# A change to a kernel

A Trainium2 kernel in raw Bass. Each change is traced through the code before it is run; then its result is given, and at the end why.

## The inputs

The reference program's inputs, by name, type and shape:

~~~text
x: float32 [1, 512, 1024]
ctx_2048: float32 [1, 8192, 1024]
mask_BxSxS2_ff0: float32 [1, 512, 8192]
L0_xattn_Wq: float32 [1024, 1024]
L0_xattn_bq: float32 [1024]
L0_xattn_Wk: float32 [1024, 1024]
L0_xattn_bk: float32 [1024]
L0_xattn_Wv: float32 [1024, 1024]
L0_xattn_bv: float32 [1024]
L0_attn_Wq: float32 [1024, 1024]
L0_attn_Wk: float32 [1024, 256]
L0_attn_Wv: float32 [1024, 256]
L0_attn_Wproj: float32 [1024, 1024]
L0_attn_q_gain: float32 [16]
L0_attn_q_A: float32 [1024, 16]
L0_attn_q_B: float32 [16, 1024]
L0_attn_k_A: float32 [1024, 16]
L0_attn_k_B: float32 [16, 256]
L0_attn_v_A: float32 [1024, 16]
L0_attn_v_B: float32 [16, 256]
L0_attn_p_A: float32 [1024, 16]
L0_attn_p_B: float32 [16, 1024]
L0_ffn_router_weight: float32 [16, 1024]
L0_ffn_e_bias: float32 [16]
L0_ffn_w_up: float32 [16, 1024, 512]
L0_ffn_w_down: float32 [16, 512, 1024]
L0_ffn_shared_up: float32 [1024, 2048]
L0_ffn_shared_down: float32 [2048, 1024]
~~~

## The kernel

This version passes the check below. Parts that the changes do not touch are left out, as marked.

~~~python
from contextlib import ExitStack
import numpy as np
import concourse.bass as bass
from concourse import mybir
F32 = mybir.dt.float32
F32R = mybir.dt.float32r
I32 = mybir.dt.int32
ALU = mybir.AluOpType
ACT = mybir.ActivationFunctionType
AX = mybir.AxisListType
P = 128
T = 512
D = 1024
TB = T // P
DB = D // P
W = 512
LN_EPS = 1e-5
def f32(ap):
    return ap.bitcast(F32)
# ... lines 20 to 25 left out
class Memory:
# ... lines 27 to 30 left out
    def psum(self, name, shape, dt=F32, stack=None):
        return (stack or self.stack).enter_context(self.nc.psum_tensor(name, shape, dt))
    def sem(self, name):
        return self.stack.enter_context(self.nc.semaphore(name))
def make_identity(pool, ident, done):
    pool.memset(ident[:, :], 0.0).then_inc(done, 1)
    pool.wait_ge(done, 1)
    pool.affine_select(out=ident[:, :], in_=ident[:, :], compare_op=ALU.not_equal, fill=1.0,
                       base=0, pattern=[[-1, P]], channel_multiplier=1).then_inc(done, 1)
class LayerNorm:
    def __init__(self, m):
        self.bn_done = m.sem("ln_bn_done")
        self.aggr_done = m.sem("ln_aggr_done")
        self.eps_done = m.sem("ln_eps_done")
        self.rstd_done = m.sem("ln_rstd_done")
        self.xn_done = m.sem("ln_xn_done")
    def stats(self, dve, turn, x, stats, mean_var, tb):
        n = TB * turn + tb
        for h in range(2):
            dve.bn_stats(stats[:, tb, h, :], x[:, tb, h * W:(h + 1) * W]).then_inc(self.bn_done, 1)
        dve.wait_ge(self.bn_done, 2 * n + 2)
        dve.bn_aggr(mean_var[:, tb, :], stats[:, tb, :, :]).then_inc(self.aggr_done, 1)
    def rstd(self, pool, turn, mean_var, rstd, consts, tb):
        n = TB * turn + tb
        pool.wait_ge(self.aggr_done, n + 1)
        pool.tensor_tensor(rstd[:, tb:tb + 1], mean_var[:, tb, 1:2], consts[:, 0:1],
                           ALU.add).then_inc(self.eps_done, 1)
        pool.wait_ge(self.eps_done, n + 1)
        pool.tensor_tensor(rstd[:, tb:tb + 1], rstd[:, tb:tb + 1], consts[:, 1:2],
                           ALU.pow).then_inc(self.rstd_done, 1)
    def norm(self, dve, turn, x, xn, mean_var, rstd, tb):
        dve.wait_ge(self.rstd_done, TB * turn + tb + 1)
        dve.tensor_scalar(xn[:, tb, :], x[:, tb, :], mean_var[:, tb, 0:1],
                          rstd[:, tb:tb + 1], ALU.subtract, ALU.mult).then_inc(self.xn_done, 1)
def cross_projections(nc, m, ins, resid, QT, K, V, raw, at, kv_loaded, ident, ln):
    QT_hi, QT_lo = QT
    K_hi, K_lo = K
    V_hi, V_lo = V
    SCALE = 1.0 / float(np.sqrt(D))
    GROUPS = 6
    HALVES = 2 * GROUPS
# ... lines 72 to 77 stand in the diff
    w_hi_done, w_split, w_used = m.sem("a_w_hi"), m.sem("a_w_split"), m.sem("a_w_used")
    out_ready, biased, out_hi, out_lo = (m.sem("a_out_ready"), m.sem("a_biased"),
                                         m.sem("a_out_hi"), m.sem("a_out_lo"))
    with ExitStack() as stage:
        sb = lambda *a: m.sb(*a, stack=stage)
        stats = sb("a_stats", [P, TB, 2, 6])
        mean_var = sb("a_mean_var", [P, TB, 2])
        rstd = sb("a_rstd", [P, TB])
        consts = sb("a_consts", [P, 2])
        b_cols = sb("a_b_cols", [P, 2 * DB])
        bv_rows = at("a_bv_rows", [P, D], F32, "s_sb")
        tmp = at("a_tmp", [P, 2, W], F32, "s_sb", 4096)
        bank = m.psum("a_banks", [P, 8, W], stack=stage)
        xT_hi = V_hi[:, 1, :, :].rearrange("p b n -> p (b n)").rearrange("p (e t) -> p e t", t=T)
        xT_lo = V_lo[:, 1, :, :].rearrange("p b n -> p (b n)").rearrange("p (e t) -> p e t", t=T)
        def w_buf(t, w):
            return t[:, 1, 4 * (w % 2):4 * (w % 2) + 4, :]
# ... lines 95 to 150 stand in the diff
                                lhs = [x[:, e, i * P:(i + 1) * P] for x in (xT_hi, xT_lo)]
                                rhs = [w_buf(x, w)[:, j, :] for x in (K_hi, K_lo)]
                            mm = matmul_3pass(bank[:, 4 * (g % 2) + i, :], *lhs, *rhs,
# ... lines 154 to 159 stand in the diff
            def _(act):
                def weights_hi(w):
                    act.wait_ge(w_loaded[w % 2], 16 * (w // 2 + 1))
                    if w >= 2:
                        if w % 2 == 0:
                            act.wait_ge(w_used, w // 2)
                        else:
# ... lines 167 to 176 stand in the diff
                                   ACT.Copy).then_inc(xt_hi_done, 1)
                for g in range(GROUPS):
                    if 2 * g + 2 < HALVES:
                        weights_hi(2 * g + 2)
                    for o in range(4 * g, 4 * g + 4):
                        act.wait_ge(biased, o + 1)
                        act.activation(out_tile(o, True), tmp[:, o % 2, :], ACT.Copy).then_inc(out_hi, 1)
                    if 2 * g + 3 < HALVES:
                        weights_hi(2 * g + 3)
# ... lines 186 to 207 stand in the diff
                        weights_lo(2 * g + 2)
                    for o in range(4 * g, 4 * g + 4):
                        i = o % 4
                        dve.wait_ge(out_ready, o + 1)
                        if o >= 2:
# ... lines 213 to 225 stand in the diff
                                          ALU.subtract).then_inc(out_lo, 1)
                    if 2 * g + 3 < HALVES:
                        weights_lo(2 * g + 3)
H, HKV, HD = 16, 4, 64
GROUP = H // HKV
RANK = 16
RMS_EPS = float(np.finfo(np.float32).eps)
MASKED = -1e30
PAIRS = H // 2
UNITS = TB * PAIRS
PIECES = 3 * TB
CHUNKS = 16
STEPS = TB * CHUNKS
SPLITS = STEPS - TB
BODY = 2 * TB
Y_BANK, FILL_BANK = 4, 5
MINC = 2 * T // P
MAXC = (2 * T - 16) // P + 16
AB_SLOTS = (0, 1, 2, 3, 4, 5, 6, 8, 10, 11, 12, 13, 14, 15, 16, 17)
PIECE_SLOTS = {8: 7, 9: 18, 10: 20, 11: 28}
ROWS_SLOTS = {0: 24, 1: 40, 2: 56}
def attention(nc, m, ins, resid, QT, K, V, raw, s_sb, PT, at, kv_loaded, ident, y_dram, ln):
    QT_hi, QT_lo = QT
    K_hi, K_lo = K
    V_hi, V_lo = V
    PT_hi, PT_lo = PT
    names = """masked rowmax newmax stats_ready exp_done pt_ready pt_hi pt_lo pv_ready acc_done sum_done
        kv_hi kv_split recip zeros_done y_cleared scores_ready""".split()
    b = {n: m.sem("b_" + n) for n in names}
    mask_loaded = [m.sem(f"b_mask_loaded{i}") for i in range(4)]
    names = """tab_loaded consts_done causal_done ab_loaded p_loaded table_hi table_split
        xt_ready xt_hi xt_lo w_hi w_split group_done lr_ready lr_hi lr_lo
        out_ready piece_out ms_done rms_done gain_done gained normed cos_done sin_done
        rotated qk_ready qk_read v_step vss vnorm vn_done
        s_ready s_masked s_max s_exp pt_ready pt_act pt_dve y_ready recip_done y_done
        yv dot along y_out ab_ready ab_added add_done""".split()
    s = {n: m.sem("c_" + n) for n in names}
    with ExitStack() as stage:
        sb = lambda *a: m.sb(*a, stack=stage)
# ... lines 265 to 270 left out
        stats, mean_var = sb("c_stats", [P, TB, 2, 6]), sb("c_mean_var", [P, TB, 2])
        rstd, consts = sb("c_rstd", [P, TB]), sb("c_consts", [P, 3])
# ... lines 273 to 278 left out
        bank = m.psum("b_banks", [P, 8, W], stack=stage)
        S_ps, T_ps = bank[:, 0:2, :], bank[:, 2:4, :]
        zeros = at("c_zeros", [P, D], F32, "lr")
        lr_s, lr_lo = at("c_lr_s", [P, T], F32R, "lr"), at("c_lr_lo", [P, T], F32R, "lr", 2048)
        qT, y = at("c_qT", [P, PAIRS, T], F32, "QT_hi"), at("c_y", [P, TB, D], F32, "QT_lo")
        A_raw, A_hi, A_lo = (at("c_A_raw", [P, DB, P], F32, "QT_hi"), at("c_A_hi", [P, DB, P], F32R, "QT_hi", 4096),
                             at("c_A_lo", [P, DB, P], F32R, "QT_hi", 8192))
        B_raw = at("c_B_raw", [P, 3, W], F32, "QT_hi", 12288)
        B = at("c_B", [P, 3, 2, W], F32R, "QT_lo", 4096)
        B_m, B_s = B[:, :, 0, :], B[:, :, 1, :]
        p_s = at("c_p_s", [P, 2, D], F32R, "QT_lo", 4096)
        kT = at("c_kT", [P, HKV, T], F32, "V_hi1")
        lr_hi = at("c_lr_hi", [P, T], F32R, "V_hi1")
        v_sb, vn = at("c_v", [P, TB, HKV * HD], F32, "V_hi1", 8192), at("c_vn", [P, TB, HKV * HD], F32, "V_hi1", 12288)
        piece = at("c_piece", [P, 3, W], F32, "V_lo1")
        sq, cosp = at("c_sq", [P, 2, W], F32, "V_lo1", 6144), at("c_cosp", [P, 2, W], F32, "V_lo1", 10240)
        along = at("c_along", [P, 2, GROUP * HD], F32, "V_lo1", 14336)
        p_sb, pT_sb = at("c_probs", [P, 2, 2, W], F32, "s_sb"), at("c_PT", [P, 2, 2, W], F32, "PT")
        p_raw, p_hi = at("c_p_raw", [P, 2, D], F32, "s_sb"), at("c_p_hi", [P, 2, D], F32R, "PT")
        v_sq = at("c_v_sq", [P, TB * HKV * HD], F32, "PT")
        xT_hi, xT_lo = (x[:, 0, :, :].rearrange("p b n -> p (b n)").rearrange("p (e t) -> p e t", t=T)
                        for x in (V_hi, V_lo))
# ... lines 301 to 303 left out
        def split_tile(hi, u):
            par, q = (u // TB + 1) % 2, u % TB
            k, v = (K_hi, V_hi) if hi else (K_lo, V_lo)
# ... lines 307 to 309 left out
        def raw_tile(u):
            n = W if u % TB < 2 else D
            return raw[:, u % 2, :].rearrange("p (b n) -> p b n", n=n)
        def x_row(t):
            return raw[:, t // 2, (t % 2) * D:(t % 2 + 1) * D]
        def raw_loaded(eng, i, turn):
            eng.wait_ge(kv_loaded[i], 16 * (SPLITS // 2 + turn + 1))
        def w_piece(x, w):
            return x[:, (w // 2) % 2, 4 * (w % 2):4 * (w % 2) + 4, :]
        def w_raw(w):
            return raw[:, w % 2, :].rearrange("p (e n) -> p e n", n=W)
        def xt_tile(x, n):
            t, h = divmod(n % (2 * TB), 2)
# ... lines 323 to 341 left out
        def slot_read(eng, k):
            if k in AB_SLOTS:
                eng.wait_ge(s["ab_added"], AB_SLOTS.index(k) + 1)
                return True
            for j, at_slot in PIECE_SLOTS.items():
                if at_slot == k:
                    eng.wait_ge(s["qk_read"], j + 1)
                    return True
            for t, at_slot in ROWS_SLOTS.items():
                if at_slot == k:
                    eng.wait_ge(s["xt_lo"], 2 * TB + 2 * t + 1)
# ... lines 353 to 364 left out
        with nc.Block() as block:
            @block.sync
            def _(sp):
                def load(base, u):
                    sp.wait_ge(b["kv_split"], base + (u - 1))
                    sp.dma_start(raw[:, u % 2, :], ins["kv"][base + u]).then_inc(kv_loaded[u % 2], 16)
                with sp.Fori(1, SPLITS // 2) as it:
                    for u in range(2):
                        load(it * 2, u)
                def load_weights(w):
                    sp.dma_start(raw[:, w % 2, :], ins["attn_w"][w]).then_inc(kv_loaded[w % 2], 16)
                sp.wait_ge(b["kv_split"], SPLITS)
                load_weights(0)
                load_weights(1)
                for i in range(2):
                    sp.wait_ge(s["w_split"], i + 1)
                    sp.dma_start(raw[:, i, :].rearrange("p (t d) -> p t d", d=D),
                                 ins["x"][2 * i:2 * i + 2].rearrange("t p d -> p t d")).then_inc(kv_loaded[i], 16)
                sp.wait_ge(b["scores_ready"], STEPS)
                sp.dma_start(A_raw[:, :, :], ins["attn_A"]).then_inc(s["ab_loaded"], 16)
                sp.dma_start(B_raw[:, :, :], ins["attn_B"]).then_inc(s["ab_loaded"], 16)
                sp.wait_ge(s["xt_ready"], TB)
                load_weights(2)
                sp.wait_ge(s["xt_ready"], 2 * TB)
                load_weights(3)
                sp.dma_start(p_raw[0:3 * RANK, :, :], ins["attn_p"]).then_inc(s["p_loaded"], 16)
                for w in range(4, 10):
                    sp.wait_ge(s["w_split"], w - 1)
                    load_weights(w)
            @block.gpsimd
            def _(pool):
                for u in range(4):
                    pool.dma_start(s_sb[:, u, :], ins["mask"][u]).then_inc(mask_loaded[u], 16)
                pool.memset(zeros[:, :], 0.0).then_inc(b["zeros_done"], 1)
                pool.dma_start(cos[:, :, :], ins["cos"]).then_inc(s["tab_loaded"], 16)
                pool.dma_start(sin[:, :, :], ins["sin"]).then_inc(s["tab_loaded"], 16)
                pool.dma_start(gain[:, :], ins["gain"].to_broadcast([P, H])).then_inc(s["tab_loaded"], 16)
                pool.dma_start(stack_mask[:, :], ins["stack_mask"]).then_inc(s["tab_loaded"], 16)
                for i, c in enumerate((LN_EPS, -0.5, 0.5)):
                    pool.memset(consts[:, i:i + 1], c).then_inc(s["consts_done"], 1)
# ... lines 405 to 408 left out
                with pool.Fori(1, STEPS // 4) as it:
                    for u in range(4):
                        pool.wait_ge(b["pt_ready"], it * 4 + (u - 3))
                        pool.dma_start(s_sb[:, u, :], ins["mask"][it * 4 + u]).then_inc(mask_loaded[u], 16)
                pool.wait_ge(s["consts_done"], 3)
                for t in range(TB):
                    ln.rstd(pool, 1, mean_var, rstd, consts, t)
                pool.wait_ge(s["tab_loaded"], 64)
                def root(j):
# ... lines 418 to 422 left out
                    pool.tensor_tensor(ms[:, j % 3, 0:n], ms[:, j % 3, 0:n],
                                       consts[:, 1:2].to_broadcast([P, n]), ALU.pow).then_inc(s["rms_done"], 1)
                def turn_by_sin(j):
                    t, n = j % TB, heads(j)
                    pool.wait_ge(s["normed"], j + 1)
                    for k in range(2):
                        pool.tensor_tensor(half(sq, j, 2, k), half(piece, j, 3, 1 - k),
                                           sin[:, t, :].unsqueeze(1).to_broadcast([P, n, 32]),
                                           ALU.mult).then_inc(s["sin_done"], 1)
                def quarter(q):
                    t, g = divmod(q, HKV)
                    rows = along[:, q % 2, :].rearrange("p (a d) -> p a d", d=HD)
                    unit = vn[:, t, g * HD:(g + 1) * HD].unsqueeze(1).to_broadcast([P, GROUP, HD])
# ... lines 436 to 466 left out
            def _(pe):
# ... lines 468 to 479 left out
                def transpose(base, u, known):
                    pe.wait_ge(b["exp_done"], base + (u + 1))
                    if known >= 2:
                        pe.wait_ge(b["pt_lo"], base + (u - 1))
                    for k in range(4):
                        mm = pe.transpose(T_ps[:, u % 2, k * P:(k + 1) * P],
                                          s_sb[:, u % 4, k * P:(k + 1) * P], ident[:, :])
                    mm.then_inc(b["pt_ready"], 1)
# ... lines 488 to 509 left out
                def turn_x(t):
                    for h in range(2):
                        n = 2 * t + h
                        pe.wait_ge(ln.xn_done, TB + t + 1)
                        if n >= 2:
                            pe.wait_ge(s["xt_lo"], n - 1)
                        else:
                            pe.wait_ge(b["masked"], STEPS)
                        for i in range(4):
                            e = 4 * h + i
                            mm = pe.transpose(xt_bank(n)[:, i * P:(i + 1) * P], x_row(t)[:, e * P:(e + 1) * P],
                                              ident[:, :])
                        mm.then_inc(s["xt_ready"], 1)
# ... lines 523 to 529 left out
                def project(g, t, first, last, out):
                    rows = slice(t * P, (t + 1) * P)
                    for e in range(first, last):
                        pe.wait_ge(s["w_split"], 2 * g + e // 4 + 1)
# ... lines 534 to 537 left out
                def low_rank():
                    pe.wait_ge(s["table_split"], 1)
                    pe.wait_ge(s["xt_lo"], 2 * TB)
# ... lines 541 to 562 left out
                pe.wait_ge(s["xt_lo"], 2)
# ... lines 564 to 566 left out
                pe.wait_ge(s["xt_lo"], 4)
                project(0, 1, 0, DB, piece_bank(1))
                turn_x(3)
                pe.wait_ge(s["xt_lo"], 6)
# ... lines 571 to 651 left out
                def turn_y(t):
                    pe.wait_ge(s["y_out"], HKV * (t + 1))
                    for h in range(2):
# ... lines 655 to 663 left out
                        mm.then_inc(s["xt_ready"], 1)
# ... lines 665 to 694 left out
                def output(o, first, last):
                    t, c = divmod(o, 2)
                    if first == 0:
                        pe.wait_ge(s["xt_lo"], 2 * TB + 2 * t + 2)
# ... lines 699 to 720 left out
            def _(act):
# ... lines 722 to 725 left out
                def pt_hi(base, u, known):
# ... lines 727 to 729 left out
                    act.activation(PT_hi[:, u % 2, :], T_ps[:, u % 2, :], ACT.Copy).then_inc(b["pt_hi"], 1)
                def weights_hi(w):
                    raw_loaded(act, w % 2, w // 2 + (w >= 2))
                    if w < 4:
                        act.wait_ge(b["scores_ready"], STEPS if w >= 2 else SPLITS)
                    else:
                        act.wait_ge(s["group_done"], w // 2 - 1)
                    if w >= 6:
                        act.wait_ge(s["ab_added"], 4 * (w - 5))
                    act.activation(w_piece(K_hi, w), w_raw(w), ACT.Copy).then_inc(s["w_hi"], 1)
                def step(base, u, known):
# ... lines 741 to 749 left out
                    if known < SPLITS:
# ... lines 751 to 753 left out
                        act.activation(split_tile(True, u), raw_tile(u), ACT.Copy).then_inc(b["kv_hi"], 1)
# ... lines 755 to 757 left out
                def xt_hi(n):
                    act.wait_ge(s["xt_ready"], n + 1)
# ... lines 760 to 763 left out
                    act.activation(xt_tile(xT_hi, n), blocks(xt_bank(n)), ACT.Copy).then_inc(s["xt_hi"], 1)
# ... lines 765 to 782 left out
                def turned_piece(j):
# ... lines 784 to 787 left out
                    act.activation(dst, blocks(turn_bank(j)), ACT.Copy).then_inc(s["qk_read"], 1)
                def pt_act(u):
# ... lines 790 to 793 left out
                    act.activation(pT_sb[:, u % 2, 0, 0:n], bank[:, 0, 0:n], ACT.Copy).then_inc(s["pt_act"], 1)
# ... lines 795 to 811 left out
                act.activation(A_hi[:, :, :], A_raw[:, :, :], ACT.Copy).then_inc(s["table_hi"], 1)
                act.activation(B_m[:, :, :], B_raw[:, :, :], ACT.Copy).then_inc(s["table_hi"], 1)
# ... lines 814 to 818 left out
                act.activation(lr_hi[:, :], bank[:, 6, :], ACT.Copy).then_inc(s["lr_hi"], 1)
# ... lines 820 to 832 left out
                act.activation(p_hi[0:3 * RANK, :, :], p_raw[0:3 * RANK, :, :], ACT.Copy).then_inc(s["table_hi"], 1)
# ... lines 834 to 871 left out
            def _(dve):
                def pt_lo(base, u):
                    dve.wait_ge(b["pt_hi"], base + (u + 1))
                    dve.tensor_tensor(PT_lo[:, u % 2, :], T_ps[:, u % 2, :], f32(PT_hi[:, u % 2, :]),
                                      ALU.subtract).then_inc(b["pt_lo"], 1)
# ... lines 877 to 896 left out
                def weights_lo(w):
                    dve.wait_ge(s["w_hi"], w + 1)
                    dve.tensor_tensor(w_piece(K_lo, w), w_raw(w), f32(w_piece(K_hi, w)),
                                      ALU.subtract).then_inc(s["w_split"], 1)
# ... lines 901 to 910 left out
                def normalize(t):
                    dve.wait_ge(ln.rstd_done, TB + t + 1)
                    dve.tensor_scalar(x_row(t), resid[:, t, :], mean_var[:, t, 0:1], rstd[:, t:t + 1],
                                      ALU.subtract, ALU.mult).then_inc(ln.xn_done, 1)
                def step(base, u, known):
# ... lines 916 to 925 left out
                    else:
# ... lines 927 to 932 left out
                        dve.tensor_tensor(change[:, qb:qb + 1], now, before,
                                          ALU.subtract).then_inc(b["stats_ready"], 1)
# ... lines 935 to 937 left out
                    if known < SPLITS:
                        dve.wait_ge(b["kv_hi"], base + (u + 1))
                        dve.tensor_tensor(split_tile(False, u), raw_tile(u), f32(split_tile(True, u)),
                                          ALU.subtract).then_inc(b["kv_split"], 1)
# ... lines 942 to 957 left out
                def xt_lo(n):
                    dve.wait_ge(s["xt_hi"], n + 1)
                    dve.tensor_tensor(xt_tile(xT_lo, n), blocks(xt_bank(n)), f32(xt_tile(xT_hi, n)),
                                      ALU.subtract).then_inc(s["xt_lo"], 1)
# ... lines 962 to 1038 left out
                def take_along(q):
# ... lines 1040 to 1042 left out
                    dve.tensor_tensor(y[:, t, cols], y[:, t, cols], along[:, q % 2, :],
                                      ALU.subtract).then_inc(s["y_out"], 1)
# ... lines 1045 to 1065 left out
                dve.tensor_tensor(A_lo[:, :, :], A_raw[:, :, :], f32(A_hi[:, :, :]),
                                  ALU.subtract).then_inc(s["table_split"], 1)
# ... lines 1068 to 1082 left out
                dve.tensor_tensor(lr_lo[:, :], bank[:, 6, :], f32(lr_hi[:, :]), ALU.subtract).then_inc(s["lr_lo"], 1)
# ... lines 1084 to 1177 left out
def ffn(nc, m, ins, resid, ident, xn_dram, y_dram, ln, out):
# ... lines 1179 to 1184 left out
    s = {n: m.sem("d_" + n) for n in names}
    rows_loaded = [m.sem(f"d_rows{t}") for t in range(TB)]
    with ExitStack() as stage:
# ... lines 1188 to 1202 left out
        stats, mean_var = sb("d_stats", [P, TB, 2, 6]), sb("d_mean_var", [P, TB, 2])
        rstd, consts = sb("d_rstd", [P, TB]), sb("d_consts", [P, 2])
# ... lines 1205 to 1227 left out
        bank = m.psum("d_banks", [P, 8, W], stack=stage)
        H_BANK, A_BANK, X_BANK, Y_BANK = 2, 3, 4, 6
        lgt = bank[:, 7, :].rearrange("p (t n) -> p t n", n=P)
        before = bank[:, 6, 0:TB * E].rearrange("p (t e) -> p t e", e=E)
# ... lines 1232 to 1246 left out
        def shared_piece_free(eng, i, before_last=None):
            if 8 <= i < 12:
                eng.wait_ge(s["logits_ready"], 1)
            elif 12 <= i < 16:
                eng.wait_ge(s["unit_ready"], i - 11)
            elif 16 <= i < 20:
                eng.wait_ge(s["unit_ready"], 24)
            elif 20 <= i < 24:
                eng.wait_ge(s["unit_ready"], 24 + i - 19)
            elif 24 <= i < 28:
                eng.wait_ge(s["unit_ready"], 36)
            elif i >= 28:
                eng.wait_ge(s["e_used"], before_last * 8 + 12)
        def shared_split(eng, i):
            if 4 <= i < 8:
                eng.wait_ge(s["s_split_pool"], i - 3)
            else:
                eng.wait_ge(s["s_split"], i + 1 if i < 4 else i - 3)
        def unit_bank(n):
            return bank[:, n % 4 if n < 12 else n % 2, :]
        def unit_bank_free(eng, n):
            if n >= 4:
                b = n - 4 if n < 14 else n - 2
                if is_up(b):
                    eng.wait_ge(s["unit_relu"], ups_before(b + 1))
                else:
                    eng.wait_ge(s["unit_added"], downs_before(b + 1))
        def last_chunk(eng):
            eng.wait_ge(s["meta_done"], 1)
# ... lines 1276 to 1278 left out
        with nc.Block() as block:
            @block.sync
            def _(sp):
                def load_shared(i):
                    if i >= 2:
                        shared_split(sp, i - 2)
                    sp.dma_start(s_raw[:, i % 2, :], ins["shared_w"][i]).then_inc(s[f"s_loaded{i % 2}"], 16)
                def load_expert(k, j, what, e):
                    if not isinstance(k, int) or k >= EXPERT_RAW:
                        sp.wait_ge(s["e_split"], k - EXPERT_RAW + 1)
                        sp.sem_inc(s["sp_waited"], 1)
                    src = ins["w_up"][e][:, 2 * j:2 * j + 2, :] if what == "up" else ins["w_down"][e][:, j, :]
                    dst = wide(e_raw[:, j, :]) if what == "up" else e_raw[:, j, :]
                    sp.dma_start(dst, src).then_inc(s[f"e_loaded{j}"], 16)
# ... lines 1293 to 1304 left out
                sp.wait_ge(ln.xn_done, 3 * TB)
                sp.dma_start(xn_dram.rearrange("(t p) d -> p t d", p=P), xn[:, :, :]).then_inc(s["xn_stored"], 16)
# ... lines 1307 to 1309 left out
                sp.wait_ge(s["xn_stored"], 16)
                sp.wait_ge(s["xt_ready"], 2 * TB)
# ... lines 1312 to 1349 left out
            def _(pool):
# ... lines 1351 to 1356 left out
                pool.memset(consts[:, 0:1], LN_EPS).then_inc(s["consts_done"], 1)
                pool.memset(consts[:, 1:2], -0.5).then_inc(s["consts_done"], 1)
# ... lines 1359 to 1386 left out
                def shared_lo(i):
                    hi, lo = shared_place(i)
                    pool.wait_ge(s["s_hi"], i + 1)
                    pool.tensor_tensor(lo, s_raw[:, i % 2, :], f32(hi), ALU.subtract).then_inc(s["s_split_pool"], 1)
# ... lines 1391 to 1431 left out
            def _(pe):
# ... lines 1433 to 1498 left out
                for n in range(2 * TB):
                    t, h = divmod(n, 2)
                    pe.wait_ge(ln.xn_done, 2 * TB + t + 1)
                    if n >= 2:
                        pe.wait_ge(s["xt_lo_done"], n - 1)
# ... lines 1504 to 1506 left out
                    mm.then_inc(s["xt_ready"], 1)
                pe.wait_ge(s["xt_lo_done"], 2 * TB)
# ... lines 1509 to 1595 left out
            def _(act):
                def shared_hi(i, before_last=None):
                    act.wait_ge(s[f"s_loaded{i % 2}"], 16 * (i // 2 + 1))
                    shared_piece_free(act, i, before_last)
                    act.activation(shared_place(i)[0], s_raw[:, i % 2, :], ACT.Copy).then_inc(s["s_hi"], 1)
# ... lines 1601 to 1612 left out
                def expert_hi(k, turn, j, first):
# ... lines 1614 to 1618 left out
                    act.activation(e_hi[:, first + j, :], e_raw[:, j, :], ACT.Copy).then_inc(s["e_hi"], 1)
                def rows_hi(c):
                    for h in range(2):
                        act.wait_ge(s["tx_ready"], c * 2 + h + 1)
                        act.activation(xgT_hi[:, 4 * h:4 * h + 4, :], blocks(bank[:, X_BANK + h, :]),
                                       ACT.Copy).then_inc(s["tx_hi"], 1)
# ... lines 1625 to 1629 left out
                def a_hi(c):
                    act.wait_ge(s["ta_ready"], c + 1)
                    act.activation(eaT_hi[:, :, :], blocks(bank[:, A_BANK, :]), ACT.Copy).then_inc(s["ta_hi"], 1)
                def y(c, k_end):
# ... lines 1634 to 1636 left out
                    act.activation(wide(y_sb[:, :]), bank[:, Y_BANK:Y_BANK + 2, :], ACT.Copy).then_inc(s["y_done"], 1)
# ... lines 1638 to 1643 left out
                act.activation(rw_pair[:, :, 0:E], rw, ACT.Copy).then_inc(s["rw_hi_done"], 1)
                for n in range(2 * TB):
                    act.wait_ge(s["xt_ready"], n + 1)
                    act.activation(xt_tile(xT_hi, n), xt_bank(n), ACT.Copy).then_inc(s["xt_hi_done"], 1)
                shared_hi(2)
                act.wait_ge(s["logits_ready"], 1)
                act.activation(lT, bank[:, 6, :], ACT.Copy).then_inc(s["lg_read"], 1)
# ... lines 1651 to 1653 left out
                act.activation(lg_lo[:, :, :], lgt[:, :, 2 * E:3 * E], ACT.Copy).then_inc(s["lg_read"], 1)
# ... lines 1655 to 1738 left out
                for t in range(TB - 1):
                    act.wait_ge(s["add_done"], t + 1)
                    act.dma_start(out[t], resid[:, t, :]).then_inc(s["out_stored"], 16)
                for c in range(2):
                    act.wait_ge(s["unit_added"], 31 + c)
                    act.wait_ge(s["add_done"], TB)
                    act.dma_start(out[TB - 1][:, c * W:(c + 1) * W],
                                  resid[:, TB - 1, c * W:(c + 1) * W]).then_inc(s["out_stored"], 16)
                act.wait_ge(s["out_stored"], 16 * (TB + 1))
            @block.vector
            def _(dve):
# ... lines 1750 to 1754 left out
                def shared_lo(i):
                    hi, lo = shared_place(i)
                    dve.wait_ge(s["s_hi"], i + 1)
                    dve.tensor_tensor(lo, s_raw[:, i % 2, :], f32(hi), ALU.subtract).then_inc(s["s_split"], 1)
                def unit_lo(n):
# ... lines 1760 to 1762 left out
                    dve.tensor_tensor(aT_lo[:, i, :], a_u[:, :], f32(aT_hi[:, i, :]),
                                      ALU.subtract).then_inc(s["unit_lo"], 1)
# ... lines 1765 to 1771 left out
                def expert_lo(k, j, first):
                    dve.wait_ge(s["e_hi"], k + 1)
                    dve.tensor_tensor(e_lo[:, first + j, :], e_raw[:, j, :], f32(e_hi[:, first + j, :]),
                                      ALU.subtract).then_inc(s["e_split"], 1)
                def rows_lo(c):
                    for h in range(2):
                        dve.wait_ge(s["tx_hi"], c * 2 + h + 1)
                        part = slice(4 * h, 4 * h + 4)
                        dve.tensor_tensor(xgT_lo[:, part, :], blocks(bank[:, X_BANK + h, :]),
                                          f32(xgT_hi[:, part, :]), ALU.subtract).then_inc(s["tx_lo"], 1)
                def a_lo(c):
                    dve.wait_ge(s["ta_hi"], c + 1)
                    dve.tensor_tensor(eaT_lo[:, :, :], blocks(bank[:, A_BANK, :]), f32(eaT_hi[:, :, :]),
                                      ALU.subtract).then_inc(s["ta_lo"], 1)
# ... lines 1786 to 1852 left out
                def route_slots():
                    for k in range(TOPK):
                        step(dve.tensor_tensor(key, before, pick[k], ALU.mult))
                        step(dve.tensor_reduce(pos[:, k, :], key, AX.X, ALU.add))
                        step(dve.tensor_tensor(key, pick[k], first_slot[:, :].unsqueeze(1).to_broadcast(eshape),
# ... lines 1858 to 1862 left out
                    for n in range(1, T // P):
# ... lines 1864 to 1866 left out
                def route_lanes():
                    for i in range(TOPK * TB):
                        k, t = divmod(i, TB)
# ... lines 1870 to 1876 left out
                for t in range(TB):
                    ln.stats(dve, 2, resid, stats, mean_var, t)
                    if t >= 1:
                        ln.norm(dve, 2, resid, xn, mean_var, rstd, t - 1)
                ln.norm(dve, 2, resid, xn, mean_var, rstd, TB - 1)
                dve.wait_ge(s["rw_hi_done"], 1)
                dve.tensor_tensor(rw_pair[:, :, 2 * E:3 * E], rw, f32(rw_pair[:, :, 0:E]),
                                  ALU.subtract).then_inc(s["rw_split"], 1)
                for n in range(2 * TB):
                    dve.wait_ge(s["xt_hi_done"], n + 1)
                    dve.tensor_tensor(xt_tile(xT_lo, n), xt_bank(n), f32(xt_tile(xT_hi, n)),
                                      ALU.subtract).then_inc(s["xt_lo_done"], 1)
# ... lines 1889 to 1989 left out
                def add_rows(t):
                    dve.wait_ge(rows_loaded[t], 16 * TOPK)
                    for k in range(TOPK):
# ... lines 1993 to 1997 left out
                        op = dve.scalar_tensor_tensor(resid[:, t, :], rows[i], weights[:, k, t:t + 1],
                                                      resid[:, t, :], ALU.mult, ALU.add)
# ... lines 2000 to 2012 left out
def build(nc, ins, out):
    xn_dram = nc.dram_tensor("xn_dram", (T, D), F32, kind="Internal").ap()
    y_dram = nc.dram_tensor("y_dram", (MAXC * P, D), F32, kind="Internal").ap()
    with ExitStack() as stack:
        m = Memory(nc, stack)
        resid = m.sb("resid", [P, TB, D])
        ident = m.sb("ident", [P, P])
        ln = LayerNorm(m)
        with ExitStack() as stage:
            sizes = {"QT_hi": 16384, "QT_lo": 16384, "K_hi": 32768, "K_lo": 32768, "V_hi": 32768, "V_lo": 32768,
                     "raw": 16384, "s_sb": 8192, "PT": 8192, "lr": 4096}
# ... lines 2024 to 2026 left out
                starts[n], end = end, end + size
            starts["V_hi1"], starts["V_lo1"] = starts["V_hi"] + 16384, starts["V_lo"] + 16384
            def at(name, shape, dt, region, extra=0):
                return nc.alloc_sbuf_tensor_at(name, shape, dt, offset=starts[region] + extra)
            QT = [at(n, [P, DB, T], F32R, n) for n in ("QT_hi", "QT_lo")]
            K = [at(n, [P, 2, DB, W], F32R, n) for n in ("K_hi", "K_lo")]
            V = [at(n, [P, 2, 4, D], F32R, n) for n in ("V_hi", "V_lo")]
            raw = at("raw", [P, 2, 2048], F32, "raw")
            s_sb = at("b_scores", [P, 4, W], F32, "s_sb")
            PT = [at(n, [P, 2, W], F32R, "PT", i * 4096) for i, n in enumerate(("b_PT_hi", "b_PT_lo"))]
            kv_loaded = [m.sem(f"kv_loaded{i}") for i in range(2)]
            cross_projections(nc, m, ins, resid, QT, K, V, raw, at, kv_loaded, ident, ln)
            attention(nc, m, ins, resid, QT, K, V, raw, s_sb, PT, at, kv_loaded, ident, y_dram, ln)
        ffn(nc, m, ins, resid, ident, xn_dram, y_dram, ln, out)
def lay_out(a):
    f = np.float32
    c = np.ascontiguousarray
    col = lambda v: v.reshape(DB, P).T
    pieces = lambda w, cols: w.reshape(-1, 4, P, cols, W).transpose(3, 0, 2, 1, 4).reshape(-1, P, 4 * W)
    x, ctx = a["x"][0], a["ctx_2048"][0]
    past = ctx[:ctx.shape[0] - T]
    k = past.reshape(-1, T, 2, 4, P).transpose(0, 2, 4, 3, 1).reshape(-1, 2, P, 4 * W)
    v = past.reshape(-1, 2, 2, P, D).transpose(0, 1, 3, 2, 4).reshape(-1, 2, P, 2 * D)
    mask = a["mask_BxSxS2_ff0"][0].reshape(TB, P, -1, W).transpose(2, 0, 1, 3)
    att = lambda n: a["L0_attn_" + n]
    ffn = lambda n: a["L0_ffn_" + n]
    A, B, low_p = np.zeros((D, P), f), np.zeros((P, 3 * W), f), np.zeros((3 * RANK, 2, D), f)
    for i in range(3):
        A[:, 32 * i:32 * i + 16], A[:, 32 * i + 16:32 * i + 32] = att("k_A"), att("v_A")
        B[32 * i:32 * i + 16, 0:256], B[32 * i + 16:32 * i + 32, 256:512] = att("k_B"), att("v_B")
        low_p[16 * i:16 * i + 16, 0], low_p[16 * i:16 * i + 16, 1] = att("p_A").T, att("p_B")
    A[:, 96:112], A[:, 112:128] = att("q_A"), att("q_A")
    B[96:112, 512:], B[112:128, 512:] = att("q_B"), att("q_B")
    low = np.zeros((P, 5), f)
    low[64:96, 0] = low[32:64, 1] = low[112:128, 1] = low[16:32, 2] = low[32:48, 3] = -1.0
    low[96:112, 4] = 1.0
    up = ffn("shared_up").reshape(DB, P, 4, 4, P).transpose(2, 3, 1, 0, 4).reshape(4, 4, P, D)
    down = ffn("shared_down").reshape(4, 4, P, D)
    inv_freq = f(1.0) / f(10000.0) ** (np.arange(0, HD, 2, dtype=f) / f(HD))
    angle = (np.arange(T, dtype=f)[:, None] * inv_freq[None, :]).astype(np.float64)
# ... lines 2067 to 2073 stand in the diff
        "mask": c(np.concatenate([mask[-1:], mask[:-1]]).reshape(-1, P, W)),
        "attn_w": c(pieces(np.concatenate([att("Wk"), att("Wv"), att("Wq"), att("Wproj")], 1), 5)),
        "attn_A": c(A.reshape(DB, P, P).transpose(1, 0, 2)),
        "attn_B": c(B.reshape(P, 3, W)),
        "attn_p": low_p,
        "stack_mask": low,
        "cos": table(np.cos(angle)),
        "sin": table(np.sin(angle)),
        "gain": c(att("q_gain").reshape(1, H)),
        "shared_w": c(np.concatenate([up, down], 1).reshape(-1, P, D)),
        "router_w": c(ffn("router_weight").T.reshape(DB, P, E).transpose(1, 0, 2)),
        "e_bias": c(ffn("e_bias").reshape(1, E)),
        "iota": np.arange(P, dtype=f).reshape(1, P),
        "rank": np.arange(E, 0, -1, dtype=f).reshape(1, E),
        "tok_id": c(np.arange(T, dtype=f).reshape(TB, P).T),
        "w_up": c(ffn("w_up").reshape(E, DB, P, MI).transpose(0, 2, 1, 3)),
        "w_down": c(ffn("w_down").reshape(E, MI // P, P, D).transpose(0, 2, 1, 3)),
    }
def kernel(**inputs):
    import concourse.bacc as bacc
    from concourse.bass_utils import run_bass_kernel_spmd
    arrays = lay_out({n: np.asarray(v) for n, v in inputs.items()})
    nc = bacc.Bacc("TRN2", target_bir_lowering=False, num_devices=1, dynamic_dma_scratch_size=8192)
    ins = {n: nc.dram_tensor(n, v.shape, mybir.dt.from_np(v.dtype), kind="ExternalInput").ap()
           for n, v in arrays.items()}
    out = nc.dram_tensor("out", (TB, P, D), F32, kind="ExternalOutput").ap()
    build(nc, ins, out)
    result = run_bass_kernel_spmd(nc, [arrays], core_ids=[0]).results[0]["out"]
    return result.reshape(1, T, D)
~~~

## The check

Each version is built for the chip and then run in the instruction-level simulator with its race detector on. The run must end, and the outputs must be finite and agree with the reference within bounds. A version can fail by a data race, a semaphore race, a deadlock, NaN or inf, wrong values, a read of memory that it has not written, or a refusal by the build. The simulator fills memory that was never written with NaN and refuses most reads of bytes that still belong to an earlier tile.

## Change 1, to the kernel above

~~~diff
--- before.py
+++ after.py
@@ -72,6 +72,7 @@
     x_loaded = [m.sem(f"a_x_loaded{t}") for t in range(TB)]
     bias_loaded = m.sem("a_bias_loaded")
     w_loaded = [m.sem(f"a_w_loaded{h}") for h in range(2)]
+    w_first = m.sem("a_w_first")
     ident_done = m.sem("a_ident_done")
     consts_done = m.sem("a_consts_done")
     xt_ready, xt_hi_done, xt_lo_done = m.sem("a_xt_ready"), m.sem("a_xt_hi"), m.sem("a_xt_lo")
@@ -95,56 +96,86 @@
         def out_tile(o, hi):
             g, i = divmod(o, 4)
             if g < 2:
-                return (QT_hi if hi else QT_lo)[:, 4 * g + i, :]
+                return (V_hi if hi else V_lo)[:, 0, i, g * W:(g + 1) * W]
             if g < 4:
-                return (K_hi if hi else K_lo)[:, 0, 4 * (g - 2) + i, :]
-            return (V_hi if hi else V_lo)[:, 0, i, (g - 4) * W:(g - 3) * W]
+                return (QT_hi if hi else QT_lo)[:, 4 * (g - 2) + i, :]
+            return (K_hi if hi else K_lo)[:, 0, 4 * (g - 4) + i, :]
+        def w_feature(x, w, j):
+            return x[:, w % 2, j * W:(j + 1) * W]
         with nc.Block() as block:
             @block.sync
             def _(sp):
-                for t in range(TB):
+                def load_x(t):
                     sp.dma_start(resid[:, t, :], ins["x"][t]).then_inc(x_loaded[t], 16)
-                for w in range(HALVES):
+                def load_half(h):
+                    sp.dma_start(raw[:, 0, h * D:(h + 1) * D],
+                                 ins["xattn_w"][0][:, h * D:(h + 1) * D]).then_inc(w_first if h == 0 else w_loaded[0], 16)
+                load_x(0)
+                load_x(1)
+                load_half(0)
+                load_x(2)
+                load_half(1)
+                load_x(3)
+                for w in range(1, HALVES):
                     if w >= 2:
-                        sp.wait_ge(w_split, w - 1)
+                        sp.wait_ge(w_split, w + 2)
                     sp.dma_start(raw[:, w % 2, :], ins["xattn_w"][w]).then_inc(w_loaded[w % 2], 16)
                 for n in range(2):
-                    sp.wait_ge(w_split, HALVES - 1 + n)
+                    sp.wait_ge(w_split, HALVES + 2 + n)
                     sp.dma_start(raw[:, n, :], ins["kv"][n]).then_inc(kv_loaded[n], 16)
             @block.gpsimd
             def _(pool):
-                pool.dma_start(b_cols[:, :], ins["xattn_b_cols"]).then_inc(bias_loaded, 16)
-                pool.dma_start(bv_rows[:, :], ins["xattn_bv"].to_broadcast([P, D])).then_inc(bias_loaded, 16)
                 pool.memset(consts[:, 0:1], LN_EPS).then_inc(consts_done, 1)
                 pool.memset(consts[:, 1:2], -0.5).then_inc(consts_done, 1)
                 make_identity(pool, ident, ident_done)
                 pool.wait_ge(consts_done, 2)
-                for t in range(TB):
-                    ln.rstd(pool, 0, mean_var, rstd, consts, t)
+                def first_weights_lo(j):
+                    pool.wait_ge(w_hi_done, j + 1)
+                    pool.tensor_tensor(w_buf(K_lo, 0)[:, j, :], w_feature(raw, 0, j), f32(w_buf(K_hi, 0)[:, j, :]),
+                                       ALU.subtract).then_inc(w_split, 1)
+                ln.rstd(pool, 0, mean_var, rstd, consts, 0)
+                ln.rstd(pool, 0, mean_var, rstd, consts, 1)
+                first_weights_lo(0)
+                first_weights_lo(1)
+                ln.rstd(pool, 0, mean_var, rstd, consts, 2)
+                first_weights_lo(2)
+                first_weights_lo(3)
+                ln.rstd(pool, 0, mean_var, rstd, consts, 3)
+                pool.dma_start(b_cols[:, :], ins["xattn_b_cols"]).then_inc(bias_loaded, 16)
+                pool.dma_start(bv_rows[:, :], ins["xattn_bv"].to_broadcast([P, D])).then_inc(bias_loaded, 16)
             @block.tensor
             def _(pe):
                 pe.wait_ge(ident_done, 2)
-                for n in range(2 * TB):
-                    t, h = divmod(n, 2)
+                def turn_x(t):
                     pe.wait_ge(ln.xn_done, t + 1)
-                    if n >= 2:
-                        pe.wait_ge(xt_lo_done, n - 1)
-                    for i in range(4):
-                        e = 4 * h + i
-                        mm = pe.transpose(bank[:, 6 + n % 2, i * P:(i + 1) * P],
-                                          resid[:, t, e * P:(e + 1) * P], ident[:, :])
-                    mm.then_inc(xt_ready, 1)
-                pe.wait_ge(xt_lo_done, 2 * TB)
+                    for h in range(2):
+                        n = 2 * t + h
+                        if n >= 2:
+                            pe.wait_ge(xt_lo_done, n - 1)
+                        for i in range(4):
+                            e = 4 * h + i
+                            mm = pe.transpose(bank[:, 6 + n % 2, i * P:(i + 1) * P],
+                                              resid[:, t, e * P:(e + 1) * P], ident[:, :])
+                        mm.then_inc(xt_ready, 1)
+                turn_x(0)
+                turn_x(1)
                 for w in range(HALVES):
                     g, h = divmod(w, 2)
-                    pe.wait_ge(w_split, w + 1)
+                    if w:
+                        pe.wait_ge(w_split, w + 4)
                     for i in range(4):
                         o = 4 * g + i
                         if h == 0 and g >= 2:
                             pe.wait_ge(biased, o - 7)
+                        if g == 1 and h == 0 and i >= 2:
+                            pe.wait_ge(xt_lo_done, 2 * TB)
+                        if g == 0:
+                            pe.wait_ge(xt_lo_done, 2 * i + h + 1)
                         for j in range(4):
                             e = 4 * h + j
-                            if g < 4:
+                            if w == 0:
+                                pe.wait_ge(w_split, j + 1)
+                            if g >= 2:
                                 lhs = [w_buf(x, w)[:, j, i * P:(i + 1) * P] for x in (K_hi, K_lo)]
                                 rhs = [xT_hi[:, e, :], xT_lo[:, e, :]]
                             else:
@@ -154,6 +185,8 @@
                                               first=e == 0, last=e == DB - 1)(pe)
                         if h == 1:
                             mm.then_inc(out_ready, 1)
+                        if w == 0 and i < 2:
+                            turn_x(i + 2)
                     if h == 0:
                         mm.then_inc(w_used, 1)
             @block.scalar
@@ -167,10 +200,19 @@
                             act.wait_ge(out_ready, 4 * (w // 2))
                     act.activation(w_buf(K_hi, w), raw[:, w % 2, :].rearrange("p (e n) -> p e n", n=W),
                                    ACT.Copy).then_inc(w_hi_done, 1)
-                weights_hi(0)
-                weights_hi(1)
+                def first_weights_hi(j):
+                    act.wait_ge(w_first if j < 2 else w_loaded[0], 16)
+                    act.activation(w_buf(K_hi, 0)[:, j, :], w_feature(raw, 0, j), ACT.Copy).then_inc(w_hi_done, 1)
+                first_weights_hi(0)
+                first_weights_hi(1)
                 for n in range(2 * TB):
                     t, h = divmod(n, 2)
+                    if n == 2:
+                        first_weights_hi(2)
+                    if n == 3:
+                        first_weights_hi(3)
+                    if n == 6:
+                        weights_hi(1)
                     act.wait_ge(xt_ready, n + 1)
                     act.activation(xT_hi[:, 4 * h:4 * h + 4, t * P:(t + 1) * P],
                                    bank[:, 6 + n % 2, :].rearrange("p (e t) -> p e t", t=P),
@@ -186,22 +228,37 @@
             @block.vector
             def _(dve):
                 def weights_lo(w):
-                    dve.wait_ge(w_hi_done, w + 1)
+                    dve.wait_ge(w_hi_done, w + 4)
+                    if w == 1:
+                        dve.wait_ge(w_split, 4)
                     dve.tensor_tensor(w_buf(K_lo, w), raw[:, w % 2, :].rearrange("p (e n) -> p e n", n=W),
                                       f32(w_buf(K_hi, w)), ALU.subtract).then_inc(w_split, 1)
-                for t in range(TB):
+                def x_stats(t):
                     dve.wait_ge(x_loaded[t], 16)
                     ln.stats(dve, 0, resid, stats, mean_var, t)
-                for t in range(TB):
-                    ln.norm(dve, 0, resid, resid, mean_var, rstd, t)
-                for n in range(2 * TB):
+                def xt_lo(n):
                     t, h = divmod(n, 2)
                     dve.wait_ge(xt_hi_done, n + 1)
                     dst = (slice(None), slice(4 * h, 4 * h + 4), slice(t * P, (t + 1) * P))
                     dve.tensor_tensor(xT_lo[dst], bank[:, 6 + n % 2, :].rearrange("p (e t) -> p e t", t=P),
                                       f32(xT_hi[dst]), ALU.subtract).then_inc(xt_lo_done, 1)
-                weights_lo(0)
+                x_stats(0)
+                x_stats(1)
+                ln.norm(dve, 0, resid, resid, mean_var, rstd, 0)
+                ln.norm(dve, 0, resid, resid, mean_var, rstd, 1)
+                xt_lo(0)
+                xt_lo(1)
+                x_stats(2)
+                xt_lo(2)
+                ln.norm(dve, 0, resid, resid, mean_var, rstd, 2)
+                xt_lo(3)
+                x_stats(3)
+                xt_lo(4)
+                ln.norm(dve, 0, resid, resid, mean_var, rstd, 3)
+                xt_lo(5)
                 weights_lo(1)
+                xt_lo(6)
+                xt_lo(7)
                 dve.wait_ge(bias_loaded, 32)
                 for g in range(GROUPS):
                     if 2 * g + 2 < HALVES:
@@ -213,13 +270,12 @@
                             dve.wait_ge(out_lo, o - 1)
                         psum = bank[:, 4 * (g % 2) + i, :]
                         if g < 2:
-                            op = dve.tensor_scalar(tmp[:, o % 2, :], psum, b_cols[:, o:o + 1], SCALE,
+                            op = dve.tensor_tensor(tmp[:, o % 2, :], psum, bv_rows[:, g * W:(g + 1) * W], ALU.add)
+                        elif g < 4:
+                            op = dve.tensor_scalar(tmp[:, o % 2, :], psum, b_cols[:, o - 8:o - 7], SCALE,
                                                    ALU.add, ALU.mult)
-                        elif g < 4:
-                            op = dve.tensor_scalar(tmp[:, o % 2, :], psum, b_cols[:, o:o + 1], None, ALU.add)
                         else:
-                            op = dve.tensor_tensor(tmp[:, o % 2, :], psum, bv_rows[:, (g - 4) * W:(g - 3) * W],
-                                                   ALU.add)
+                            op = dve.tensor_scalar(tmp[:, o % 2, :], psum, b_cols[:, o - 8:o - 7], None, ALU.add)
                         op.then_inc(biased, 1)
                         dve.wait_ge(out_hi, o + 1)
                         dve.tensor_tensor(out_tile(o, False), tmp[:, o % 2, :], f32(out_tile(o, True)),
@@ -2067,7 +2123,7 @@
     table = lambda t: c(t.astype(f).reshape(TB, P, HD // 2).transpose(1, 0, 2))
     return {
         "x": c(x.reshape(TB, P, D)),
-        "xattn_w": c(np.concatenate([pieces(a["L0_xattn_W" + n].T, 2) for n in "qkv"])),
+        "xattn_w": c(np.concatenate([pieces(a["L0_xattn_W" + n].T, 2) for n in "vqk"])),
         "xattn_b_cols": c(np.concatenate([col(a["L0_xattn_bq"]), col(a["L0_xattn_bk"])], 1)),
         "xattn_bv": c(a["L0_xattn_bv"].reshape(1, D)),
         "kv": c(np.concatenate([k, v], 1).reshape(-1, P, 2048)),
~~~

### Trace

1. The hunks, in order.
- Semaphore `w_first` is added.
- `out_tile`: groups 0-1 now write V (slot 0), 2-3 QT, 4-5 K (slot 0). `w_feature` is new.
- sync: x loads are interleaved with two 1024-column halves of weight piece 0. Split waits become `w + 2` and `HALVES + 2 + n`.
- gpsimd: `first_weights_lo(0..3)` writes K_lo slot 1 and increments `w_split`. Bias DMAs move to the end.
- tensor: `turn_x` is interleaved with w=0 matmuls. The operand branch flips to `g >= 2`.
- scalar: `first_weights_hi(0..3)`, with `weights_hi(1)` at n == 6.
- vector: `w_hi_done` wait is `w + 4`, stats/norm/xt_lo are interleaved, bias ops are permuted.
- host: weight order is "vqk".

2. Counts of `w_hi_done`. ACT alone increments it: four `first_weights_hi` give 1..4, then `weights_hi(1)` gives 5 and piece w gives w+4. Pool waits `j + 1` for feature j. DVE waits `w + 4`: w=1 is 5, w=6 is 10, w=11 is 15. All match.

3. Counts of `w_split`, which now has two producers. Could a DVE increment stand in for a Pool one? Pool gives 1..4. DVE's first increment is `weights_lo(1)`, guarded by `dve.wait_ge(w_split, 4)`, so it can only be 5. PE waits `j + 1` on w=0 and `w + 4` afterwards (5 for w=1, 15 for w=11). No value is ambiguous.

4. Reuse of raw. The load of w=2 waits for 4: all of Pool's low parts, each after ACT's read of the same feature, so raw[:, 0] is free. w=3 waits for 5, which is DVE on piece 1. w=11 waits for 13 = 9 + 4. The kv loads wait for 14 (piece 10) and 15 (piece 11). The final value is 4 + 11 = 15, so none is unreachable.

5. Arrival of piece 0. Half 0 fills raw[:, 0, 0:1024], features 0 and 1, signalled by `w_first`. Half 1 fills 1024:2048, features 2 and 3, signalled by `w_loaded[0]` = 16. ACT waits `w_first if j < 2 else w_loaded[0]` for 16. Can the DMA of w=2 on `w_loaded[0]` mix with half 1? It is issued only after `w_split` 4, which needs `first_weights_hi(3)`, which saw the full 16. Then w=2 makes 32, which `weights_hi(2)` awaits as `16 * (2 // 2 + 1)`. Each half owns its semaphore while in flight, so the shared-semaphore hazard in the Trainium skill's DMA page does not arise.

6. Operands of the Pool subtraction: `w_buf(K_lo, 0)[:, j, :]` is [P, 512] in K_lo[:, 1, j, :], the inputs are raw columns j*512 onwards and the K_hi slice just written. All are in SBUF, so the Trainium skill's rule that GpSimd cannot touch PSUM is kept. The ffn part has the same kind of Pool subtraction, `pool.tensor_tensor(lo, s_raw..., f32(hi), ALU.subtract)`. Shapes agree.

7. Weight slot reuse. `weights_hi(2)` overwrites K_hi slot 0 after `w_used` 1, which sits on the last w=0 matmul (i=3). `turn_x` runs only for `i < 2` and its `mm` is local to it, so the outer `mm` is the matmul. DVE's K_lo write for w=2 follows `w_hi_done` 6, after `w_used` 1, after PE had waited for Pool's four. `weights_hi(3)` waits `out_ready` 4, the end of w=1. Ordered.

8. Transposes and PSUM. `turn_x(0)` writes banks 6 and 7 freely; n=2 waits `xt_lo_done` 1, n=7 waits 6. Low split n follows hi split n, so both readers of a bank are done before it is rewritten. The w=0 and w=1 matmuls use banks 0-3. Could group 1 hit banks 6 and 7 while the last transposes are still being read? For w=2, i=0,1 use banks 4 and 5, and i >= 2 waits `xt_lo_done` 8. That closes it. Group 2 returns to bank 0 after `biased` 1 (o=8), bank 3 after 4.

9. Do transposes issued between open accumulation groups disturb the partial sums? Clearing covers one 2 KiB bank by the Trainium skill's PSUM page; the transposes write banks 6 and 7 only, while groups in banks 0-3 stay open over w=0 and w=1.

10. Partial xT reads. On w=0, tile i reads xT tokens i*128.. for e 0..3, written by n=2i; the wait is `2 * i + 1`, exactly that. On w=1, e 4..7 come from n=2i+1 and the wait is 2i+2. Meanwhile ACT and DVE write token block 2 or 3, other columns. This depends on the flipped operands: g=0 uses `x[:, e, i * P:(i + 1) * P]` as stationary, never all 512 tokens. Groups 2-5 read all tokens, after `xt_lo_done` 8 was passed in group 1.

11. Deadlock walk.
- DVE does stats 0 and 1. Pool makes rstd 0 and 1. DVE does norms 0 and 1. PE transposes n=0,1.
- ACT has done hi features 0 and 1 from an ungated load, splits n=0,1, then feature 2, n=2, feature 3, n=3.
- DVE does xt_lo 0,1, stats 2, xt_lo 2. PE's n=2,3 need `xn_done` 2 and `xt_lo_done` 1 and 2.
- Pool does low 0,1, rstd 2 (aggr 3 is present), low 2,3, with nothing pending on PE's matmuls. DVE then does norm 2, xt_lo 3, stats 3.
- PE has `w_split` 4 and xt_lo 1, runs tile 0, then `turn_x(2)` with `xn_done` 3, so DVE's xt_lo 4 is fed. Pool's rstd 3 follows stats 3, then norm 3, xt_lo 5.
- ACT does `weights_hi(1)` before waiting for n=6, so DVE's `weights_lo(1)` does not depend on n=6. PE runs tile 1 and `turn_x(3)` with `xn_done` 4, xt_lo 5 and 6, all earlier in DVE's order. xt_lo 6 and 7 follow, releasing tiles 2 and 3.
No cycle appears.

12. Group loop. ACT `weights_hi(2)` needs `w_used` 1, DVE `weights_lo(2)` needs `w_hi_done` 6, then o=0 needs `out_ready` 1 from w=1, which needs `w_split` 5 and xt_lo 2. All come earlier. Bias DMAs follow rstd 3 on Pool, whose waits do not touch the group loop, and DVE waits for 32. Fine.

13. LayerNorm order. `ln.stats` counts stay 2n+2 with t ascending. Norm t in place follows rstd t, which follows the aggregate of t and so both bn_stats reads. PE reads resid[:, t] only after `xn_done` t+1. Interleaving leaves every count in order.

14. Values. `pieces` yields column half, then contraction half, so "vqk" gives V at w 0-3, Q at 4-7, K at 8-11. Outputs: g=0,1 go to V[:, 0, i, g*W:] with bv_rows g*W; o=8..15 go to QT blocks 0..7 with b_cols 0..7 and SCALE; o=16..23 go to K[:, 0, 0..7] with columns 8..15 = bk. All consistent.

15. Overlap of the early V output with xT: V outputs fill V[:, 0]; xT is V[:, 1]. K outputs fill K[:, 0], weights K[:, 1]. bv_rows (4096 bytes) and tmp at +4096 are disjoint. No SBUF is added. One semaphore is added; the ffn names are left out, so the total is not formed.

16. The riskiest accesses are the partial xT reads on w=0, closed by `pe.wait_ge(xt_lo_done, 2 * i + h + 1)`, and the dual-producer `w_split`, closed by `dve.wait_ge(w_split, 4)`. No fault was found, so the forecast is a pass, with small doubt left to unprinted helpers.

Verdict before the run: it passes the check (chance of passing: 92 in 100).

### Result

The version passed the check. It also gave the right result on a Trainium2 chip.

## Why change 1 passed

A near version failed with a semaphore race:

~~~text
SemaphoreRace: Activation (I-808) waits for semaphore $112 a_w_loaded0 >= 16, which can be met by SP (I-66) (incremented it to 16) and also by SP (I-68) (incremented it to 32): on hardware the wait may pass after either.
~~~

From that version to this one:

~~~diff
--- before.py
+++ after.py
@@ -73,4 +73,5 @@
     bias_loaded = m.sem("a_bias_loaded")
     w_loaded = [m.sem(f"a_w_loaded{h}") for h in range(2)]
+    w_first = m.sem("a_w_first")
     ident_done = m.sem("a_ident_done")
     consts_done = m.sem("a_consts_done")
@@ -100,6 +101,4 @@
                 return (QT_hi if hi else QT_lo)[:, 4 * (g - 2) + i, :]
             return (K_hi if hi else K_lo)[:, 0, 4 * (g - 4) + i, :]
-        def w_loaded_upto(eng, w):
-            eng.wait_ge(w_loaded[w % 2], 16 * (w // 2 + 1 + (w % 2 == 0)))
         def w_feature(x, w, j):
             return x[:, w % 2, j * W:(j + 1) * W]
@@ -111,5 +110,5 @@
                 def load_half(h):
                     sp.dma_start(raw[:, 0, h * D:(h + 1) * D],
-                                 ins["xattn_w"][0][:, h * D:(h + 1) * D]).then_inc(w_loaded[0], 16)
+                                 ins["xattn_w"][0][:, h * D:(h + 1) * D]).then_inc(w_first if h == 0 else w_loaded[0], 16)
                 load_x(0)
                 load_x(1)
@@ -120,5 +119,5 @@
                 for w in range(1, HALVES):
                     if w >= 2:
-                        sp.wait_ge(w_split, 4 + w - 2 if w > 2 else 4)
+                        sp.wait_ge(w_split, w + 2)
                     sp.dma_start(raw[:, w % 2, :], ins["xattn_w"][w]).then_inc(w_loaded[w % 2], 16)
                 for n in range(2):
@@ -194,5 +193,5 @@
             def _(act):
                 def weights_hi(w):
-                    w_loaded_upto(act, w)
+                    act.wait_ge(w_loaded[w % 2], 16 * (w // 2 + 1))
                     if w >= 2:
                         if w % 2 == 0:
@@ -203,5 +202,5 @@
                                    ACT.Copy).then_inc(w_hi_done, 1)
                 def first_weights_hi(j):
-                    act.wait_ge(w_loaded[0], 16 * (j // 2 + 1))
+                    act.wait_ge(w_first if j < 2 else w_loaded[0], 16)
                     act.activation(w_buf(K_hi, 0)[:, j, :], w_feature(raw, 0, j), ACT.Copy).then_inc(w_hi_done, 1)
                 first_weights_hi(0)
@@ -231,4 +230,6 @@
                 def weights_lo(w):
                     dve.wait_ge(w_hi_done, w + 4)
+                    if w == 1:
+                        dve.wait_ge(w_split, 4)
                     dve.tensor_tensor(w_buf(K_lo, w), raw[:, w % 2, :].rearrange("p (e n) -> p e n", n=W),
                                       f32(w_buf(K_hi, w)), ALU.subtract).then_inc(w_split, 1)
~~~

The easiest place to break was the split load of weight piece 0. `load_half(0)` and `load_half(1)` are both issued with no wait between them, and ACT wants features 0 and 1 before half 1 has landed. The line that keeps this right is `.then_inc(w_first if h == 0 else w_loaded[0], 16)`, with the matching wait `act.wait_ge(w_first if j < 2 else w_loaded[0], 16)`.

In the near version both halves incremented `w_loaded[0]`, and ACT waited for `16 * (j // 2 + 1)`, which is 16 for j = 0 and 1. The message names that wait on `a_w_loaded0 >= 16` and the two SP increments, to 16 and to 32; I-66 and I-68 are the two halves, since these are the first two increments of that semaphore in SP's order. The rule comes from the message. The Trainium skill's DMA page gives the reason: two DMAs in flight on one semaphore can fill each other's count before the first has fully landed.

With `w_first`, each half has its own count. The next increment of `w_loaded[0]`, for w = 2, is issued only after `sp.wait_ge(w_split, w + 2)` reaches 4, which follows ACT's read of feature 3. The wait value `16 * (w // 2 + 1)` then fits the single remaining half: 32 at w = 2.

The trace in hindsight. Step 5 decided it. Step 10 is false in "write token block 2 or 3": during tile 0 it is the splits of n = 2 and n = 3, which are block 1, that can be running, since PE turns block 2 only after tile 0; those are still other columns. Step 11 is false in "xt_lo 6 and 7 follow, releasing tiles 2 and 3": tile 2 waits for count 5, met by `xt_lo(4)`, and tile 3 for count 7, met by `xt_lo(6)`; there is still no cycle. Step 16 ranks `dve.wait_ge(w_split, 4)` as a closing line, but the order already holds through PE, which passes `w_split` 4 before `turn_x(2)` feeds `xt_lo(4)`. The pass settles the semaphore total left open in step 15. Step 9 leaned on `matmul_3pass`, whose body is left out.

To carry over. When one load is split into two DMAs whose halves are consumed separately, check that no wait counts only one of them while the other, in flight with it, increments the same semaphore, and recount every later wait on the semaphore that keeps the second half.
